# A change to a kernel

A Trainium2 kernel in Tile. Each change is traced through the code before it is run; then its result is given, and at the end why.

## The inputs

From the reference program:

~~~python
kernel_name = 'mk_decoder_preln_d2_seqx_r4_3a4373'
~~~

The reference program's inputs, by name, type and shape:

~~~text
x: float32 [16, 112, 256]
ctx_1024: float32 [16, 375, 256]
L0_attn_Wq: float32 [256, 256]
L0_attn_bq: float32 [256]
L0_attn_Wk: float32 [256, 256]
L0_attn_bk: float32 [256]
L0_attn_Wv: float32 [256, 256]
L0_attn_bv: float32 [256]
L0_attn_Wo: float32 [256, 256]
L0_attn_bo: float32 [256]
L0_xattn_W_Q: float32 [256, 256]
L0_xattn_b_Q: float32 [256]
L0_xattn_W_K: float32 [256, 256]
L0_xattn_b_K: float32 [256]
L0_xattn_W_V: float32 [256, 256]
L0_xattn_b_V: float32 [256]
L0_xattn_W_O: float32 [256, 256]
L0_xattn_b_O: float32 [256]
L0_ffn_gate_w: float32 [256, 16]
L0_ffn_gate_b: float32 [16]
L0_ffn_shared_wg: float32 [256, 128]
L0_ffn_shared_wu: float32 [256, 128]
L0_ffn_shared_wd: float32 [128, 256]
L0_ffn_experts_wg: float32 [16, 256, 128]
L0_ffn_experts_wu: float32 [16, 256, 128]
L0_ffn_experts_wd: float32 [16, 128, 256]
L1_attn_W_qkv: float32 [256, 3072]
L1_attn_W_out: float32 [1024, 256]
L1_xattn_g1: float32 [256]
L1_xattn_b1: float32 [256]
L1_xattn_g2: float32 [256]
L1_xattn_b2: float32 [256]
L1_xattn_Wq: float32 [256, 512]
L1_xattn_Wkv: float32 [256, 1024]
L1_xattn_Wout: float32 [512, 256]
L1_xattn_bout: float32 [256]
L1_ffn_router_w: float32 [256, 8]
L1_ffn_router_b: float32 [8]
L1_ffn_w_c_fc: float32 [8, 256, 1024]
L1_ffn_b_c_fc: float32 [8, 1, 1024]
L1_ffn_w_gate: float32 [8, 256, 1024]
L1_ffn_b_gate: float32 [8, 1, 1024]
L1_ffn_w_c_proj: float32 [8, 1024, 256]
L1_ffn_b_c_proj: float32 [8, 1, 256]
~~~

## The kernel

This version passes the check below. Parts that the changes do not touch are left out, as marked.

~~~python
from contextlib import ExitStack
import numpy as np
import concourse.bass as bass
import concourse.tile as tile
from concourse import mybir
from concourse._compat import with_exitstack
F32 = mybir.dt.float32
U32 = mybir.dt.uint32
AF = mybir.ActivationFunctionType
ALU = mybir.AluOpType
AX = mybir.AxisListType
PSUM = bass.MemoryType.PSUM
DRAM = bass.MemoryType.DRAM
B, L, D = 16, 112, 256
S = 375
KC = 125
NKC = S // KC
NT = B * L
E0 = 16
BLK = 128
NB0 = (2 * NT + E0 * (BLK - 1)) // BLK
E1, CAP, HF = 8, 33, 1024
NSLOT = B * CAP
EPS_LN = 1e-5
EPS_Z = 1e-6
BIG = 1e30
def _constants():
# ... lines 28 to 34 left out
    block = np.concatenate(
        [p[:, None] // 16 == np.arange(128)[None, :] // 16, p[:, None] // 16 == half[None, :]], axis=1
    )
    rows = lambda r: np.broadcast_to(np.asarray(r, np.float32)[None, :], (128, len(r)))
    parts = {
        "ident": np.eye(128),
        "tok": tok,
        "parity": np.stack([even * 0.25, ~even * 0.25], axis=1),
        "block": block,
        "before": p[:, None] < np.arange(L)[None, :],
        "ones": np.ones((128, 128)),
        "rev16": rows(E0 - np.arange(E0)),
        "rev8": rows(E1 - np.arange(E1)),
        "io8": rows(np.arange(E1)),
        "slots": rows(np.arange(E1 * CAP)),
        "base": rows(CAP * np.arange(B)),
        "sincos": rows(np.concatenate([sin, cos])),
        "one16": (p[:, None] % 32 == 16),
        "later": np.concatenate(
# ... lines 54 to 57 left out
            ],
            axis=1,
        ),
        "same": p[:, None] % E0 == np.arange(E0)[None, :],
        "full": rows(BLK * np.arange(NT // BLK)),
        "lower": rows((np.arange(E0)[None, :] < np.arange(E0)[:, None]).ravel()),
        "io_blk": rows(np.arange(NB0)),
        "row_id": 2 * p[:, None] + np.concatenate([2 * L * np.arange(B) + k for k in range(2)])[None, :],
        "none_id": 2 * NT + p[:, None],
    }
    at, out, o = {}, [], 0
    for name, a in parts.items():
        at[name] = (o, a.shape[1])
        out.append(np.asarray(a, np.float32))
        o += a.shape[1]
    return np.ascontiguousarray(np.concatenate(out, axis=1)), at
CONSTS, CONST_AT = _constants()
@with_exitstack
def tile_decoder(ctx: ExitStack, tc: tile.TileContext, t: dict, out: bass.AP):
    nc = tc.nc
    def pool(stack, name, bufs, **kw):
        return stack.enter_context(tc.tile_pool(name=name, bufs=bufs, **kw))
    cp = pool(ctx, "const", 1)
    xp = pool(ctx, "x", 1)
    sm = pool(ctx, "small", 3)
    wp = pool(ctx, "w", 1)
    ps = {}
    def psum_pools(singles=False):
        stack = ExitStack()
        kw = dict(space=PSUM, reuse_waits="tile")
        if singles:
            ps["T"] = ps["M"] = pool(stack, "psB", 8, **kw), "B"
        else:
            ps["S"] = pool(stack, "psS", 2, **kw), "S"
            ps["T"] = pool(stack, "psT", 2, **kw), "T"
            ps["M"] = pool(stack, "psM", 2, **kw), "M"
        return stack
    banks = psum_pools()
    dr = pool(ctx, "dram", 1, space=DRAM)
    def pair():
        return ps["S"][0].tile([128, 2, 512], F32, tag=ps["S"][1], name="pS")
    def bankT():
        return ps["T"][0].tile([128, 512], F32, tag=ps["T"][1], name="pT")
    def bankM():
        return ps["M"][0].tile([128, 512], F32, tag=ps["M"][1], name="pM")
    mm = nc.tensor.matmul
    def mm_sum(o, terms):
        for i, (l, r) in enumerate(terms):
            mm(o, l, r, start=(i == 0), stop=(i == len(terms) - 1))
    def bcast(ap, n):
        return ap.unsqueeze(len(ap.shape)).to_broadcast(list(ap.shape) + [n])
    def over(ap, n):
        return ap.unsqueeze(1).to_broadcast([ap.shape[0], n, ap.shape[1]])
    x = xp.tile([L, B, D], F32, tag="x", name="x_res")
    xnT = xp.tile([128, 2, NT], F32, tag="xnT", name="xnT")
    for g in range(4):
        nc.sync.dma_start(x[:, 4 * g : 4 * g + 4, :], t["x"][4 * g : 4 * g + 4].rearrange("b l d -> l b d"))
    call = cp.tile([128, CONSTS.shape[1]], F32, tag="call", name="call")
    first = CONST_AT["later"][0]
    nc.scalar.dma_start(call[:, :first], t["consts"][:, :first])
    def const(name, p=128):
        o, n = CONST_AT[name]
        return call[:p, o : o + n]
    ident = const("ident")
    ones = const("ones")
    eps = cp.tile([128, 1], F32, tag="eps", name="eps")
    nc.gpsimd.memset(eps, EPS_LN)
    power = cp.tile([128, B * NKC], F32, tag="power", name="power")
    nc.gpsimd.memset(power, -0.5)
    def rows_of(w):
        return w.rearrange("(c p) n -> p c n", p=128)
    WR = 6144
    w_all = wp.tile([128, 3 * WR], F32, tag="w", name="w_all")
    def load_w(at, parts):
        views, o = [], at
        for w in parts:
            c, k = w.shape[0] // 128, w.shape[1]
            v = w_all[:, o : o + c * k].rearrange("p (c n) -> p c n", c=c)
            nc.sync.dma_start(v, rows_of(w))
            views.append(v)
            o += c * k
        return views
    w_attn0 = load_w(2 * WR, [t["L0_attn_Wq"], t["L0_attn_Wk"], t["L0_attn_Wv"], t["L0_attn_Wo"]])
    bqkv = cp.tile([L, 3, D], F32, tag="bqkv", name="bqkv")
    for i, n in enumerate(("bq", "bk", "bv")):
        nc.gpsimd.dma_start(bqkv[:, i, :], t[f"L0_attn_{n}"].partition_broadcast(L))
    bV = cp.tile([KC, D], F32, tag="bV", name="bV")
    nc.gpsimd.dma_start(bV, t["L0_xattn_b_V"].partition_broadcast(KC))
    gate_b = cp.tile([L, E0], F32, tag="gate_b", name="gate_b")
    nc.gpsimd.dma_start(gate_b, t["L0_ffn_gate_b"].partition_broadcast(L))
    router_b = cp.tile([L, E1], F32, tag="router_b", name="router_b")
    nc.gpsimd.dma_start(router_b, t["L1_ffn_router_b"].partition_broadcast(L))
    gate_w = cp.tile([128, 2, E0], F32, tag="gate_w", name="gate_w")
    nc.gpsimd.dma_start(gate_w, rows_of(t["L0_ffn_gate_w"]))
    router_w = cp.tile([128, 2, E1], F32, tag="router_w", name="router_w")
    nc.gpsimd.dma_start(router_w, rows_of(t["L1_ffn_router_w"]))
    row_b = cp.tile([128, 3 * D], F32, tag="row_b", name="row_b")
    nc.gpsimd.memset(row_b, 0.0)
    for i, n in enumerate(("L0_attn_bo", "L0_xattn_b_O", "L1_xattn_bout")):
        nc.gpsimd.dma_start(row_b[0:1, i * D : (i + 1) * D], t[n].unsqueeze(0))
    def row_bias(i, m, rows=row_b):
        return (ones[:, :m], rows[:, i * D : (i + 1) * D])
    n_v = 12 + E1 * HF // 128
    vs_ = ExitStack()
    vp = pool(vs_, "vrows", 1)
    vrow = vp.tile([n_v, 128], F32, tag="vrow", name="vrow")
    for i, n in enumerate(
        ("L0_xattn_b_Q", "L0_xattn_b_K", "L1_xattn_g1", "L1_xattn_b1", "L1_xattn_g2", "L1_xattn_b2")
    ):
        nc.gpsimd.dma_start(vrow[2 * i : 2 * i + 2, :], t[n].rearrange("(r c) -> r c", c=128))
    nc.gpsimd.dma_start(vrow[12:, :], t["L1_ffn_b_c_fc"].rearrange("e o (r c) -> (e o r) c", c=128))
    grow = vp.tile([n_v - 12, 128], F32, tag="grow", name="grow")
    nc.gpsimd.dma_start(grow, t["L1_ffn_b_gate"].rearrange("e o (r c) -> (e o r) c", c=128))
    vT = cp.tile([128, 2 * n_v - 12], F32, tag="vT", name="vT")
    pv = bankT()
    nc.tensor.transpose(pv[:, :n_v], vrow, ident[:n_v, :n_v])
    nc.tensor.transpose(pv[:, n_v : 2 * n_v - 12], grow, ident[: n_v - 12, : n_v - 12])
    nc.vector.tensor_copy(vT, pv[:, : 2 * n_v - 12])
    vs_.close()
    def vec(i):
        return vT[:, i : i + 1]
    cmv = cp.tile([KC, B * NKC, 2], F32, tag="cmv", name="cmv")
    def load_ctx(lp, b):
        cx = lp.tile([KC, NKC, D], F32, tag="cx", name="cx", bufs=2)
        nc.sync.dma_start(cx, t["ctx_1024"][b].rearrange("(c p) d -> p c d", p=KC))
        return cx
    w_xattn0 = load_w(2 * WR + 2048, [t[f"L0_xattn_W_{n}"] for n in "QKVO"])
    def rstd_of(mv, shape, tag):
        r = sm.tile(shape, F32, tag=f"rstd{tag}", name="rstd", bufs=2)
        nc.scalar.activation(r, mv[:, :, 1], AF.Sqrt, bias=eps[: shape[0]], scale=1.0)
        nc.vector.reciprocal(r, r)
        return r
    def stats_of(mv, src):
        st = sm.tile([src.shape[0], 6], F32, tag=f"st{src.shape[0]}", name="st", bufs=4)
        nc.vector.bn_stats(st, src)
        nc.vector.bn_aggr(mv, st)
    def normed(dst, src, mv, r):
        nc.vector.tensor_scalar(dst, src, mv, r, ALU.subtract, ALU.mult)
    def layernorm(lp, keep=None, also=None, affine=None):
        mv = sm.tile([L, B, 2], F32, tag="mv", name="mv", bufs=2)
# ... lines 198 to 200 left out
        for g in range(4):
            xn = keep[:, 4 * g : 4 * g + 4, :] if keep is not None else lp.tile([L, 4, D], F32, tag="xn", name="xn")
# ... lines 203 to 207 left out
            if affine is not None:
                mv2 = sm.tile([L, 4, 2], F32, tag="mv2", name="mv2", bufs=2)
# ... lines 210 to 214 left out
            for c in range(2):
                pt = bankT()
                for i in range(4):
                    nc.tensor.transpose(
                        pt[:, i * L : (i + 1) * L], xn[:, i, c * 128 : (c + 1) * 128], ident[:L, :L]
                    )
                dst = xnT[:, c, g * 4 * L : (g + 1) * 4 * L]
                if affine is not None:
                    nc.scalar.activation(
                        dst, pt[:, : 4 * L], AF.Identity, bias=vec(affine[1] + c), scale=vec(affine[0] + c)
                    )
                elif c == 0:
                    nc.vector.tensor_copy(dst, pt[:, : 4 * L])
                else:
                    nc.scalar.copy(dst, pt[:, : 4 * L])
    def rstd_pow(r, var):
        nc.gpsimd.tensor_scalar(r, var, EPS_LN, None, ALU.add)
        nc.gpsimd.tensor_tensor(r, r, power[: r.shape[0], : r.shape[1]], ALU.pow)
    def norm_one(lp, b, keep=None, affine=None, dst=None):
        if keep is None:
            mv = sm.tile([L, 2], F32, tag="nmv", name="nmv", bufs=4)
            r = sm.tile([L, 1], F32, tag="nr", name="nr", bufs=4)
        else:
            mv, r = keep[0][:, b, :], keep[1][:, b : b + 1]
        xn = lp.tile([L, D], F32, tag="xn", name="xn", bufs=3) if dst is None else dst
        stats_of(mv, x[:, b, :])
        rstd_pow(r, mv[:, 1:2])
        normed(xn, x[:, b, :], mv[:, 0:1], r)
        if affine is not None:
            mv2 = sm.tile([L, 2], F32, tag="nmv", name="nmv", bufs=4)
            r2 = sm.tile([L, 1], F32, tag="nr", name="nr", bufs=4)
            stats_of(mv2, xn)
            rstd_pow(r2, mv2[:, 1:2])
            normed(xn, xn, mv2[:, 0:1], r2)
        def to_xnT():
# ... lines 250 to 266 left out
    def xT(c, b, n=1):
        return xnT[:, c, b * L : (b + n) * L]
    def top_two(lp, v, n, rev):
        bn = lambda name: lp.tile([L, B, n], F32, tag=f"tt_{name}", name=name, bufs=1)
        b1 = lambda name: lp.tile([L, B], F32, tag=f"tt_{name}", name=name, bufs=1)
        got = []
        cur = v
        for k in range(2):
            m, at, oh = b1(f"m{k}"), b1(f"at{k}"), bn(f"oh{k}")
            eq = bn("eq")
            nc.vector.tensor_reduce(m, cur, AX.X, ALU.max)
# ... lines 278 to 293 left out
    def logits_of(lp, w, bias, n):
        pl = bankM()
        for b in range(B):
            mm_sum(pl[:L, b * n : (b + 1) * n], [(xT(c, b), w[:, c, :]) for c in range(2)])
        lg = lp.tile([L, B, n], F32, tag="lg", name="lg", bufs=1)
        nc.vector.tensor_tensor(
            lg, pl[:L, : B * n].rearrange("p (b n) -> p b n", n=n), over(bias, B), ALU.add
        )
        return lg
    with ExitStack() as ph:
        lp = pool(ph, "a0", 2)
        l1 = pool(ph, "a0one", 1)
        wq, wk, wv, wo = w_attn0
        attnT = l1.tile([128, 2, L, B], F32, tag="attnT", name="attnT")
# ... lines 308 to 311 left out
        def part1(b):
# ... lines 313 to 316 left out
            qk = lp.tile([L, 32, 16], F32, tag="qk", name="qk", bufs=3)
            qkf = qk.rearrange("p h d -> p (h d)")
            nc.vector.tensor_tensor(qkf, ps[:L, 0, :], bqkv[:, 0:2, :].rearrange("p i d -> p (i d)"), ALU.add)
            va = lp.tile([L, 2, 136], F32, tag="va", name="va", bufs=3)
# ... lines 321 to 327 left out
            top = sm.tile([L, 32], F32, tag="a0top", name="top")
# ... lines 329 to 331 left out
            tot = sm.tile([L, 32], F32, tag="a0tot", name="tot")
# ... lines 333 to 336 left out
        def part2(b, qk, va):
            q = qk[:, :16, :].rearrange("p h d -> p (h d)")
            k = qk[:, 16:, :].rearrange("p h d -> p (h d)")
            kf = lp.tile([L, 4, D], F32, tag="kf", name="kf")
            ck = lp.tile([L, D], F32, tag="ck", name="ck")
            nc.vector.tensor_scalar(ck, k, -1.0, 1.0, ALU.mult, ALU.add)
            for i, src in enumerate((k, ck)):
                nc.vector.tensor_scalar(kf[:, 2 * i, :], src, sin_p, None, ALU.mult)
                nc.vector.tensor_scalar(kf[:, 2 * i + 1, :], src, cos_p, None, ALU.mult)
            pq = bankT()
            for hf in range(2):
                nc.tensor.transpose(pq[:, hf * L : (hf + 1) * L], q[:, hf * 128 : (hf + 1) * 128], ident[:L, :L])
            pq3 = pq[:, : 2 * L].rearrange("p (h l) -> p h l", l=L)
            qf = lp.tile([128, 2, 4, L], F32, tag="qf", name="qf")
            cq = lp.tile([128, 2, L], F32, tag="cq", name="cq")
            nc.scalar.activation(cq, pq3, AF.Copy, bias=1.0, scale=-1.0)
            for s in range(2):
                nc.vector.tensor_tensor(qf[:, :, s, :], pq3, over(sc[:, s, :], 2), ALU.mult)
                nc.gpsimd.tensor_tensor(qf[:, :, 2 + s, :], cq, over(sc[:, s, :], 2), ALU.mult)
            kv = lp.tile([128, 2, 4, 136], F32, tag="kv", name="kv")
            for hf in range(2):
# ... lines 358 to 367 left out
                for br in range(2):
                    nc.vector.tensor_tensor(
                        kv[:, hf, 2 * br : 2 * br + 2, :],
                        pk[:, br, :272].rearrange("p (s n) -> p s n", s=2),
                        over(block, 2),
                        ALU.mult,
                    )
            return qf, kv
        def part3(b, qf, kv):
# ... lines 377 to 384 left out
            z = sm.tile([L, 2, 2, 8], F32, tag="z", name="z")
            nc.vector.tensor_scalar(z, o4[:, :, :, 128:], EPS_Z, None, ALU.max)
            nc.vector.reciprocal(z, z)
            a = lp.tile([L, 2, D], F32, tag="a", name="a")
            for br in range(2):
                nc.vector.tensor_tensor(
                    a[:, br, :].rearrange("p (h g m) -> p h g m", h=2, m=16),
                    o4[:, br, :, :128].rearrange("p h (g m) -> p h g m", m=16),
                    bcast(z[:, br], 16),
                    ALU.mult,
                )
            nc.gpsimd.tensor_add(a[:, 0, :], a[:, 0, :], a[:, 1, :])
# ... lines 397 to 420 left out
    for c in range(2):
        for i, n in enumerate(("wg", "wu")):
            o = c * 256 + i * 128
            nc.scalar.dma_start(
# ... lines 425 to 428 left out
    w_sh = w_all[:, 2 * WR + 4096 : 2 * WR + 4864]
    for i, n in enumerate(("wg", "wu")):
        nc.scalar.dma_start(
            w_sh[:, i * 256 : (i + 1) * 256].rearrange("p (c n) -> p c n", c=2), rows_of(t[f"L0_ffn_shared_{n}"])
        )
    nc.scalar.dma_start(w_sh[:, 512:], t["L0_ffn_shared_wd"])
    nc.scalar.dma_start(call[:, first:], t["consts"][:, first:])
    RW = D + 2
    f0s = ExitStack()
    f0 = pool(f0s, "f0keep", 1)
    xrow = f0.tile([L, B, RW], F32, tag="xrow", name="xrow")
    lg = f0.tile([L, B, E0], F32, tag="lg", name="lg")
    fill = f0.tile([128, RW], F32, tag="fill", name="fill")
    xg = dr.tile([NB0 * BLK, RW], F32, tag="xg", name="xg")
    yo = dr.tile([2 * NT + BLK, D], F32, tag="yo", name="yo")
    nc.gpsimd.memset(fill, 0.0)
    nc.gpsimd.tensor_copy(fill[:, D : D + 1], const("none_id"))
    nc.scalar.dma_start(
        xg.rearrange("(j p) d -> p j d", p=BLK), fill.unsqueeze(1).to_broadcast([128, NB0, RW])
    )
    def swiglu(sp, pg, pu, n):
        sg = sp.tile([128, n], F32, tag=f"sg{n}", name="sg", bufs=3)
        nc.scalar.activation(sg, pg, AF.Silu)
        nc.vector.tensor_tensor(sg, sg, pu, ALU.mult)
        return sg
    with ExitStack() as ph:
        layernorm(pool(ph, "x0n", 2))
    with ExitStack() as ph:
        lp = pool(ph, "x0", 2)
        l1 = pool(ph, "x0one", 1)
        wq, wk, wv, wo = w_xattn0
        NQ = 4
        bank = bankT
        twice = lambda shape, name: [l1.tile(shape, F32, tag=f"{name}{i}", name=f"{name}{i}") for i in range(2)]
        kz, qz = twice([128, NQ, S], "kz"), twice([128, NQ, L], "qz")
        va, mx = twice([KC, NKC, 16, 32], "va"), twice([L, NQ, 4, 32], "mx")
        one16 = const("one16")
        for i in range(2):
# ... lines 467 to 473 left out
            )
        def spread(dst, src):
            for g in range(NQ):
                for i in range(4):
                    p = 64 * (g % 2) + 16 * i
                    nc.sync.dma_start(dst[32 * i : 32 * i + 16, g, :], src[p : p + 16, g // 2, :])
        cTs = {}
        cxs = {b: load_ctx(lp, b) for b in range(2)}
        def prep(b, part):
            if part == 0:
                if b + 2 < B:
                    cxs[b + 2] = load_ctx(lp, b + 2)
                cT = lp.tile([128, 2, S], F32, tag="cT", name="cT", bufs=1)
                for c in range(2):
                    pt = bank()
                    for j in range(NKC):
                        nc.tensor.transpose(
                            pt[:, j * KC : (j + 1) * KC],
                            cxs[b][:, j, c * 128 : (c + 1) * 128],
                            ident[:KC, :KC],
                        )
                    nc.scalar.copy(cT[:, c, :], pt[:, :S])
                cTs[b] = cT
                qn = lp.tile([128, 2, L], F32, tag="qn", name="qn", bufs=1)
# ... lines 498 to 503 left out
                for hf in range(2):
                    nc.vector.tensor_scalar(
                        qn[:, hf, :], pq[:, hf * L : (hf + 1) * L], vec(hf), 0.25, ALU.add, ALU.mult
                    )
                spread(qz[b % 2], qn)
            if part == 1:
                cT = cTs[b]
                kn = lp.tile([128, 2, S], F32, tag="kn", name="kn", bufs=1)
# ... lines 512 to 516 left out
            if part == 2:
                cT = cTs.pop(b)
                for j in range(NKC):
                    pv = bank()
                    mm_sum(pv[:KC, :D], [(cT[:, c, j * KC : (j + 1) * KC], wv[:, c, :]) for c in range(2)])
                    nc.vector.tensor_tensor(
                        va[b % 2][:, j, :, :16],
                        pv[:KC, :D].rearrange("p (h d) -> p h d", d=16),
                        bV.rearrange("p (h d) -> p h d", d=16),
                        ALU.add,
                    )
                cx = cxs.pop(b)
                for j in range(NKC):
                    stats_of(cmv[:, b * NKC + j, :], cx[:, j, :])
        def scores(b, g):
            ps = [bank() for _ in range(4)]
            for i in range(4):
                r = slice(32 * i, 32 * i + 32)
                mm(ps[i][:L, :S], qz[b % 2][r, g, :], kz[b % 2][r, g, :], start=True, stop=True)
            for i in range(4):
                nc.vector.tensor_reduce(
                    mx[b % 2][:, g, i, 16:17], ps[i][:L, :S], AX.X, ALU.max, negate=True
                )
        def shifted(b, g):
            pm = bank()
            nc.tensor.transpose(pm[:, :L], mx[b % 2][:, g].rearrange("p i e -> p (i e)"), ident[:L, :L])
            qm = lp.tile([128, L], F32, tag="qm", name="qm")
            nc.vector.tensor_tensor(qm, pm[:, :L], qz[b % 2][:, g, :], ALU.add)
            return qm
        def weights(b, g, qm):
            pw = [bank() for _ in range(4)]
            for j in range(NKC):
                for i in range(4):
                    r = slice(32 * i, 32 * i + 32)
                    mm(
                        pw[i][:KC, j * L : (j + 1) * L],
                        kz[b % 2][r, g, j * KC : (j + 1) * KC],
                        qm[r, :],
                        start=True,
                        stop=True,
                    )
            pr = lp.tile([KC, 4, NKC * L], F32, tag="pr", name="pr")
            for i in range(4):
                nc.scalar.activation(pr[:, i, :], pw[i][:KC, : NKC * L], AF.Exp)
            return pr
        oqs, os_ = {}, {}
        def values(b, g, pr):
            po = bank()
            for j in range(NKC):
                for i in range(4):
                    mm(
# ... lines 568 to 570 left out
                        start=(j == 0),
                        stop=(j == NKC - 1),
                    )
            if g == 0:
                oqs[b] = lp.tile([128, NQ, L], F32, tag="oq", name="oq")
            nc.scalar.copy(oqs[b][:, g, :], po[:, :L])
        def divide(b):
# ... lines 578 to 582 left out
            rd = sm.tile([L, 16], F32, tag="rd0", name="rd", bufs=2)
            nc.vector.reciprocal(rd, p3[:, :, 16])
            o = lp.tile([L, D], F32, tag="o", name="o")
            nc.vector.tensor_tensor(
                o.rearrange("p (h d) -> p h d", d=16), p3[:, :, :16], bcast(rd, 16), ALU.mult
            )
            os_[b] = o
        def out_T(b):
            o = os_.pop(b)
            oT = lp.tile([128, 2, L], F32, tag="oT", name="oT")
            pt = bank()
            for c in range(2):
                nc.tensor.transpose(pt[:, c * L : (c + 1) * L], o[:, c * 128 : (c + 1) * 128], ident[:L, :L])
            nc.scalar.copy(oT, pt[:, : 2 * L].rearrange("p (c l) -> p c l", l=L))
            return oT
        def out_proj(b, oT):
            po = bank()
            mm_sum(po[:L, :D], [(oT[:, c, :], wo[:, c, :]) for c in range(2)] + [row_bias(1, L)])
            nc.vector.tensor_add(x[:, b, :], x[:, b, :], po[:L, :D])
            late.append(norm_one(None, b, dst=xrow[:, b, :D]))
            nc.gpsimd.tensor_add(x[:, b, :], x[:, b, :], xrow[:, b, :D])
        late = []
        def logits(b):
            pl = bank()
            mm_sum(pl[:L, :E0], [(xT(c, b), gate_w[:, c, :]) for c in range(2)])
            nc.vector.tensor_tensor(lg[:, b, :], pl[:L, :E0], gate_b, ALU.add)
        def shared_up(g):
            pg, pu = bank(), bank()
            for i, p in enumerate((pg, pu)):
                mm_sum(
                    p[:, : 4 * L],
                    [(w_sh[:, i * 256 + c * 128 : i * 256 + (c + 1) * 128], xT(c, 4 * g, 4)) for c in range(2)],
                )
            return swiglu(lp, pg[:, : 4 * L], pu[:, : 4 * L], 4 * L)
        def shared_down(g, act):
            for j in range(2):
                po = bank()
                for i in range(2):
                    a = (2 * j + i) * L
                    mm(po[:L, i * D : (i + 1) * D], act[:, a : a + L], w_sh[:, 512:], start=True, stop=True)
                b = 4 * g + 2 * j
                xb = x[:, b : b + 2, :].rearrange("p b d -> p (b d)")
                nc.vector.tensor_add(xb, xb, po[:L, :])
        with tc.manual_schedule(engines={mybir.EngineType.PE}):
            for part in range(3):
                prep(0, part)
# ... lines 629 to 669 left out
    with ExitStack() as ph:
        lp = pool(ph, "f0", 2)
        l1 = pool(ph, "f0one", 1)
        bank = bankT
        one = lambda shape, name: l1.tile(shape, F32, tag=name, name=name)
        with tc.manual_schedule(engines={mybir.EngineType.PE}):
# ... lines 676 to 695 left out
            mm_sum(pn[:L, :E0], [(cnt[:, i, :], const("same")) for i in range(2)])
            nt = one([L, E0, NT // BLK], "nt")
            nc.vector.tensor_tensor(
                nt, over(const("full", L), E0), bcast(pn[:L, :E0], NT // BLK), ALU.is_lt
            )
            nb, sb, end = one([L, E0], "nb"), one([L, E0], "sb"), one([L, E0], "end")
            nc.vector.tensor_reduce(nb, nt, AX.X, ALU.add)
            lo = one([L, E0, E0], "lo")
            nc.vector.tensor_tensor(
                lo, const("lower", L).rearrange("p (e f) -> p e f", f=E0), over(nb, E0), ALU.mult
            )
            nc.vector.tensor_reduce(sb, lo, AX.X, ALU.add)
            pos = one([L, B, E0], "pos")
            nc.vector.scalar_tensor_tensor(
                pos, over(sb, B), float(BLK), pr[:L, : B * E0].rearrange("p (b n) -> p b n", n=E0), ALU.mult, ALU.add
            )
            slots = []
            for k, o in enumerate((oh0, oh1)):
                at, su = one([L, B], f"at{k}"), l1.tile([L, B], U32, tag=f"su{k}", name=f"su{k}")
                nc.vector.tensor_tensor(o, o, pos, ALU.mult)
                nc.vector.tensor_reduce(at, o, AX.X, ALU.add)
                nc.vector.tensor_copy(su, at)
                slots.append(su)
            tot = one([L, B], "tot")
            meta = one([L, 2, B, 2], "meta")
            nc.vector.tensor_add(tot, v0, v1)
            nc.vector.reciprocal(tot, tot)
            nc.vector.tensor_copy(meta[:, :, :, 0], const("row_id", L).rearrange("p (k b) -> p k b", k=2))
            for k, v in enumerate((v0, v1)):
                nc.vector.tensor_mul(meta[:, k, :, 1], v, tot)
            nc.vector.tensor_add(end, sb, nb)
            eb = l1.tile([1, NB0, E0], F32, tag="eb", name="eb")
            nc.vector.tensor_tensor(
                eb, over(end[:1], NB0), bcast(const("io_blk", 1), E0), ALU.is_le
            )
            ebs = l1.tile([1, NB0], F32, tag="ebs", name="ebs")
            nc.vector.tensor_reduce(ebs, eb, AX.X, ALU.add)
            nc.vector.tensor_scalar(ebs, ebs, float(E0 - 1), 768.0, ALU.min, ALU.mult)
            ebi = l1.tile([1, NB0], U32, tag="ebi", name="ebi")
            nc.vector.tensor_copy(ebi, ebs)
            for k in range(2):
                for g in range(4):
                    nc.vector.tensor_copy(xrow[:, 4 * g : 4 * g + 4, D:], meta[:, k, 4 * g : 4 * g + 4, :])
                    for b in range(4 * g, 4 * g + 4):
                        nc.gpsimd.indirect_dma_start(
                            out=xg[:, :],
                            out_offset=bass.IndirectOffsetOnAxis(ap=slots[k][:, b : b + 1], axis=0),
                            in_=xrow[:, b, :],
                            in_offset=None,
                        )
            xbs, xTs, cols, acts, aTs = {}, {}, {}, {}, {}
            def fetch(j):
                if j < NB0:
                    xbs[j] = lp.tile([BLK, RW], F32, tag="xb", name="xb", bufs=8)
                    nc.sync.dma_start(xbs[j], xg[j * BLK : (j + 1) * BLK, :])
            def turn(j):
                pt = bank()
                for c in range(2):
                    nc.tensor.transpose(pt[:, c * BLK : (c + 1) * BLK], xbs[j][:, c * 128 : (c + 1) * 128], ident)
                xTs[j] = lp.tile([128, 2 * BLK], F32, tag="bxT", name="bxT", bufs=3)
                nc.vector.tensor_copy(xTs[j], pt[:, : 2 * BLK])
            def up(j):
                cols[j] = nc.tensor.value_load(ebi[0:1, j : j + 1], min_val=0, max_val=(E0 - 1) * 768)
                xt = xTs.pop(j)
                pu = bank()
                mm_sum(
                    pu[:, :256],
                    [(xt[:, c * BLK : (c + 1) * BLK], ew[:, bass.ds(cols[j] + c * 256, 256)]) for c in range(2)],
                )
                acts[j] = swiglu(lp, pu[:, :128], pu[:, 128:256], 128)
            def turn_act(j):
                pt = bank()
                nc.tensor.transpose(pt[:, :BLK], acts.pop(j), ident)
                aTs[j] = lp.tile([128, BLK], F32, tag="aT", name="aT", bufs=3)
                nc.scalar.copy(aTs[j], pt[:, :BLK])
            def down(j):
                xb = xbs.pop(j)
                po = bank()
                mm(po[:, :D], aTs.pop(j), ew[:, bass.ds(cols.pop(j) + 512, D)], start=True, stop=True)
                os_ = lp.tile([BLK, D], F32, tag="os", name="os", bufs=4)
                nc.scalar.activation(os_, po[:, :D], AF.Copy, scale=xb[:, D + 1 : D + 2])
                to = lp.tile([BLK, 1], U32, tag="to", name="to", bufs=4)
                nc.vector.tensor_copy(to, xb[:, D : D + 1])
                nc.gpsimd.indirect_dma_start(
                    out=yo[:, :],
                    out_offset=bass.IndirectOffsetOnAxis(ap=to[:, 0:1], axis=0),
                    in_=os_[:, :],
                    in_offset=None,
                )
            for j in range(5):
                fetch(j)
            for n in range(NB0 + 3):
                if n < NB0:
                    fetch(n + 5)
                    turn(n)
                if 0 <= n - 1 < NB0:
                    up(n - 1)
                if 0 <= n - 2 < NB0:
                    turn_act(n - 2)
                if 0 <= n - 3:
                    down(n - 3)
    f0s.close()
    w_xattn1 = load_w(0, [t[f"L1_{n}"] for n in ("xattn_Wq", "xattn_Wkv", "xattn_Wout", "attn_W_out")])
    def load_ffn1(e):
        return load_w(
            (e + 1) % 3 * WR, [t["L1_ffn_w_c_fc"][e], t["L1_ffn_w_gate"][e], t["L1_ffn_w_c_proj"][e]]
        )
    w_ffn1 = {}
    mv1 = cp.tile([L, B, 2], F32, tag="mv1", name="mv1")
    r1 = cp.tile([L, B], F32, tag="r1", name="r1")
    with ExitStack() as ph:
        lp = pool(ph, "a1", 2)
        w_q, w_k, w_v = w_qkv
        wq, wkv, wo, w_o = w_xattn1
        bank = bankT
        bout = lp.tile([L, D], F32, tag="bout", name="bout", bufs=1)
        nc.gpsimd.dma_start(bout, t["L1_xattn_bout"].partition_broadcast(L))
        cr = lp.tile([KC, B * NKC], F32, tag="cr", name="cr", bufs=1)
        rstd_pow(cr, cmv[:, :, 1])
        rows = lambda k: slice(64 * k, 64 * k + 64)
        late = []
        def evac(n, dst, src):
            if n % 2:
                nc.scalar.copy(dst, src)
            else:
                nc.vector.tensor_copy(dst, src)
        def project(oT, w, n_c, b, **ln):
            po = bank()
            mm_sum(po[:L, :D], [(oT[:, c, :], w[:, c, :]) for c in range(n_c)])
            nc.vector.tensor_add(x[:, b, :], x[:, b, :], po[:L, :D])
            late.append(norm_one(lp, b, **ln))
        qk1, v1 = {}, {}
        def pieces1(g):
            p, u = g // 2, g % 2
            def qk_piece(i, m0):
                if (i, m0) == (0, 0):
                    qk1[g] = lp.tile([128, 2, 4, 2 * L], F32, tag="qk", name="qk")
                w = w_q if i == 0 else w_k
                pq = bank()
                for m in range(2):
# ... lines 836 to 839 left out
                    )
                src = pq[:, : 4 * L].rearrange("p (m l) -> p m l", m=2)
                dst = qk1[g][:, i, m0 : m0 + 2, :]
                if i == 0:
                    nc.scalar.mul(dst, src, 0.125)
                else:
                    nc.vector.tensor_copy(dst, src)
            def v_piece(i):
                if i == 0:
                    v1[g] = lp.tile([L, 2, 512], F32, tag="v", name="v")
                pv = bank()
                mm_sum(pv[:L, :], [(xT(c, 2 * p + i), w_v[:, c, u * 512 : (u + 1) * 512]) for c in range(2)])
                evac(1, v1[g][:, i, :], pv[:L, :])
# ... lines 853 to 855 left out
        def scores1(g, i):
            ps = [bank() for _ in range(2)]
            for s in range(4):
                for k in range(2):
                    q, kk = (qk1[g][rows(k), j, s, i * L : (i + 1) * L] for j in range(2))
                    mm(ps[k][:L, s * L : (s + 1) * L], q, kk, start=True, stop=True)
            top = sm.tile([L, 2, 4], F32, tag="top1", name="top", bufs=2)
            pr = lp.tile([L, 2, 4, L], F32, tag="pr", name="pr")
# ... lines 864 to 869 left out
            den = sm.tile([L, 2, 4], F32, tag="den1", name="den", bufs=2)
            nc.vector.tensor_reduce(den, pr, AX.X, ALU.add)
            nc.vector.reciprocal(den, den)
            for k in range(2):
                nc.gpsimd.tensor_tensor(pr[:, k], pr[:, k], bcast(den[:, k, :], L), ALU.mult)
            return pr
        def turned1(pr):
            pT = lp.tile([L, 2, 4, L], F32, tag="pT", name="pT")
            for k in range(2):
                pt = bank()
                for s in range(4):
                    nc.tensor.transpose(pt[:L, s * L : (s + 1) * L], pr[:, k, s, :], ident[:L, :L])
                evac(k, pT[:, k].rearrange("p s l -> p (s l)"), pt[:L, : 4 * L])
            return pT
        oT1 = {}
        def values1(g, i, pT):
            b, u = 2 * (g // 2) + i, g % 2
            if u == 0:
                oT1[b] = lp.tile([128, 8, L], F32, tag="oT", name="oT", bufs=2)
            po = bank()
            for s in range(4):
                for k in range(2):
                    h = 2 * s + k
                    mm(
                        po[rows(k), s * L : (s + 1) * L],
                        v1[g][:, i, h * 64 : (h + 1) * 64],
                        pT[:, k, s, :],
# ... lines 897 to 903 left out
        def fetch(b):
            if b < B:
                cxs[b] = load_ctx(lp, b)
        def c_piece(b, c):
            if c == 0:
                fetch(b + 2)
                for j in range(NKC):
                    n = b * NKC + j
                    normed(cxs[b][:, j, :], cxs[b][:, j, :], cmv[:, n, 0:1], cr[:, n : n + 1])
                cTs[b] = lp.tile([128, 2, S], F32, tag="cT", name="cT", bufs=1)
            pt = bank()
            for j in range(NKC):
                nc.tensor.transpose(
                    pt[:, j * KC : (j + 1) * KC], cxs[b][:, j, c * 128 : (c + 1) * 128], ident[:KC, :KC]
                )
            nc.scalar.activation(cTs[b][:, c, :], pt[:, :S], AF.Identity, bias=vec(10 + c), scale=vec(8 + c))
        def k_piece(b, m):
            if m == 0:
                kTs[b] = lp.tile([128, 4, S], F32, tag="qk", name="kt")
            pk = bank()
            mm_sum(pk[:, :S], [(wkv[:, c, m * 128 : (m + 1) * 128], cTs[b][:, c, :]) for c in range(2)])
            nc.scalar.copy(kTs[b][:, m, :], pk[:, :S])
        def v_piece(b, j):
            if j == 0:
                vs[b] = lp.tile([KC, NKC, 512], F32, tag="v", name="vt")
            pv = bank()
            mm_sum(pv[:KC, :], [(cTs[b][:, c, j * KC : (j + 1) * KC], wkv[:, c, 512:]) for c in range(2)])
            nc.vector.tensor_copy(vs[b][:, j, :], pv[:KC, :])
        def q_piece(g, m):
            if m == 0:
                qTs[g] = lp.tile([128, 4, 4 * L], F32, tag="qt", name="qt")
            pq = bank()
            mm_sum(pq[:, : 4 * L], [(wq[:, c, m * 128 : (m + 1) * 128], xT(c, 4 * g, 4)) for c in range(2)])
            nc.scalar.mul(qTs[g][:, m, :], pq[:, : 4 * L], 0.125)
        def scores(b, u):
            ps = [bank() for _ in range(4)]
            for s in range(2):
                for k in range(2):
                    m = 2 * u + s
                    mm(
                        ps[2 * s + k][:L, :S],
                        qTs[b // 4][rows(k), m, (b % 4) * L : (b % 4 + 1) * L],
                        kTs[b][rows(k), m, :],
                        start=True,
                        stop=True,
                    )
            top = sm.tile([L, 4], F32, tag="top2", name="top", bufs=2)
            den = sm.tile([L, 4], F32, tag="den2", name="den", bufs=2)
            pr = lp.tile([L, 4, S], F32, tag="pr", name="pr")
            for i in range(4):
                nc.vector.tensor_reduce(top[:, i : i + 1], ps[i][:L, :S], AX.X, ALU.max, negate=True)
                nc.scalar.activation(
                    pr[:, i, :],
                    ps[i][:L, :S],
                    AF.Exp,
                    bias=top[:, i : i + 1],
                    scale=1.0,
                    accum_out=den[:, i : i + 1],
                )
                if i % 2:
                    nc.vector.reciprocal(den[:, i - 1 : i + 1], den[:, i - 1 : i + 1])
                    for n in (i - 1, i):
                        nc.gpsimd.tensor_scalar(pr[:, n, :], pr[:, n, :], den[:, n : n + 1], None, ALU.mult)
            return pr
        def turned(pr):
            pT = lp.tile([KC, 12, L], F32, tag="pT", name="pT")
            for q in range(3):
                pt = bank()
                for n in range(4 * q, 4 * q + 4):
                    i, j = n // 3, n % 3
                    nc.tensor.transpose(
                        pt[:KC, (n % 4) * L : (n % 4 + 1) * L], pr[:, i, j * KC : (j + 1) * KC], ident[:L, :L]
                    )
                evac(q, pT[:, 4 * q : 4 * q + 4, :].rearrange("p n l -> p (n l)"), pt[:KC, : 4 * L])
            return pT
        oT2 = {}
        def values(b, u, pT):
            if u == 0:
                oT2[b] = lp.tile([128, 4, L], F32, tag="oT", name="oT", bufs=2)
            po = bank()
            for s in range(2):
                for j in range(NKC):
                    for k in range(2):
                        h = 4 * u + 2 * s + k
                        mm(
                            po[rows(k), s * L : (s + 1) * L],
                            vs[b][:, j, h * 64 : (h + 1) * 64],
                            pT[:, 3 * (2 * s + k) + j, :],
                            start=(j == 0),
                            stop=(j == NKC - 1),
                        )
            nc.vector.tensor_copy(
                oT2[b][:, 2 * u : 2 * u + 2, :].rearrange("p s l -> p (s l)"), po[:, : 2 * L]
            )
        def do(ps):
            for f in ps:
                f()
        def flush(n):
            while len(late) > n:
                late.pop(0)()
        def combine(b):
            yb = lp.tile([L, 2, D], F32, tag="yb", name="yb", bufs=2)
            nc.sync.dma_start(yb, yo[2 * L * b : 2 * L * (b + 1), :].rearrange("(l k) d -> l k d", k=2))
            for k in range(2):
                nc.vector.tensor_add(x[:, b, :], x[:, b, :], yb[:, k, :])
        w_ffn1[0] = load_ffn1(0)
        G = B
        x1_first = (
            [lambda c=c: c_piece(0, c) for c in range(2)]
            + [lambda m=m: q_piece(0, m) for m in range(4)]
            + [lambda m=m: k_piece(0, m) for m in range(4)]
            + [lambda j=j: v_piece(0, j) for j in range(3)]
        )
        with tc.manual_schedule(engines={mybir.EngineType.PE}):
            for b in range(4):
                combine(b)
                late.append(norm_one(lp, b))
            flush(0)
            todo = [f for g in range(G) for f in pieces1(g)]
# ... lines 1023 to 1027 left out
            units = [(g, i) for g in range(G) for i in range(2)]
            for n, (g, i) in enumerate(units):
                nxt = scores1(*units[n + 1]) if n + 1 < len(units) else None
                pT = turned1(pr)
                flush(0)
                if n % 2 == 0 and n // 2 + 4 < B:
                    combine(n // 2 + 4)
                    late.append(norm_one(lp, n // 2 + 4))
                if n and units[n - 1][0] % 2:
                    b = 2 * (units[n - 1][0] // 2) + units[n - 1][1]
# ... lines 1038 to 1048 left out
            units = [(b, u) for b in range(B) for u in range(2)]
            for n, (b, u) in enumerate(units):
                pT = turned(pr)
                pr = scores(*units[n + 1]) if n + 1 < len(units) else None
# ... lines 1053 to 1083 left out
    with ExitStack() as ph:
        l1 = pool(ph, "f1one", 1)
        lp = pool(ph, "f1", 2)
        eo = dr.tile([E1 * NSLOT, D], F32, tag="eo", name="eo")
        lg = logits_of(l1, router_w, router_b, E1)
        (oh0, v0), (oh1, v1) = top_two(l1, lg, E1, const("rev8", L))
        b1 = lambda name: l1.tile([L, B], F32, tag=name, name=name)
# ... lines 1091 to 1099 left out
        before = const("before", L)
        mm_sum(pc[:L, 0, : B * E1], [(before, oh[0])])
        mm_sum(pc[:L, 1, : B * E1], [(before, oh[1]), (ones[:L, :L], oh[0])])
        tmp = l1.tile([L, B, E1], F32, tag="tmp", name="tmp")
        slot, row = [], []
        for k in range(2):
# ... lines 1106 to 1115 left out
            r = l1.tile([L, B], U32, tag=f"r{k}", name=f"r{k}")
# ... lines 1117 to 1122 left out
        einT = l1.tile([128, 2, E1, NSLOT], F32, tag="einT", name="einT")
        slots = const("slots", L)
        for b in range(B):
            dm = lp.tile([L, E1 * CAP], F32, tag="dm", name="dm")
            d1 = lp.tile([L, E1 * CAP], F32, tag="d1", name="d1")
            nc.vector.tensor_scalar(d1, slots, slot[0][:, b : b + 1], None, ALU.is_equal)
            nc.vector.scalar_tensor_tensor(dm, slots, slot[1][:, b : b + 1], d1, ALU.is_equal, ALU.add)
            xn = lp.tile([L, D], F32, tag="xn", name="xn")
# ... lines 1131 to 1142 left out
        NJ = HF // 128
        def hidden(e, j, hT):
            wf, wg, _ = w_ffn1[e]
            for s in range(2):
# ... lines 1147 to 1155 left out
                gt = lp.tile([128, half], F32, tag="gt", name="gt", bufs=2)
# ... lines 1157 to 1166 left out
        def outputs(e, hT):
            wo = w_ffn1[e][2]
            be = lp.tile([128, D], F32, tag="be", name="be")
            nc.gpsimd.dma_start(be, t["L1_ffn_b_c_proj"][e, 0].partition_broadcast(128))
            s0 = 0
            for n in (106, 106, 106, 106, 104):
# ... lines 1173 to 1175 left out
                os_ = lp.tile([128, D], F32, tag="os", name="os", bufs=3)
# ... lines 1177 to 1180 left out
        for e in range(E1):
            hT = lp.tile([128, NJ, NSLOT], F32, tag="hT", name="hT")
# ... lines 1183 to 1190 left out
        for b in range(B):
            for k in range(2):
                got = lp.tile([L, D], F32, tag="got", name="got", bufs=4)
# ... lines 1194 to 1204 left out
_OUTS = [((B, L, D), "float32")]
def kernel(**inputs):
# ... lines 1207 to 1213 left out
    for name, a in laid.items():
        a = np.ascontiguousarray(a)
        arrays[f"in_{name}_dram"] = a
        args[name] = nc.dram_tensor(f"in_{name}_dram", a.shape, mybir.dt.from_np(a.dtype), kind="ExternalInput").ap()
    outs = [
        nc.dram_tensor(f"out_{i}_dram", shape, mybir.dt.from_np(np.dtype(dtype)), kind="ExternalOutput").ap()
# ... lines 1220 to 1226 left out
~~~

## The check

Each version is built for the chip and then run in the instruction-level simulator with its race detector on. The run must end, and the outputs must be finite and agree with the reference within bounds. A version can fail by a data race, a semaphore race, a deadlock, NaN or inf, wrong values, a read of memory that it has not written, or a refusal by the build. The simulator fills memory that was never written with NaN and refuses most reads of bytes that still belong to an earlier tile. Tile gives a tile its slot at its first write; tiles of one tag take their slots in the order in which the code first writes them, while other ready work may be reordered; a deadlock over slots is found when the kernel is built.

## Change 1, to the kernel above

~~~diff
--- before.py
+++ after.py
@@ -122,7 +122,7 @@
     ones = const("ones")
     eps = cp.tile([128, 1], F32, tag="eps", name="eps")
     nc.gpsimd.memset(eps, EPS_LN)
-    power = cp.tile([128, B * NKC], F32, tag="power", name="power")
+    power = cp.tile([128, NKC], F32, tag="power", name="power")
     nc.gpsimd.memset(power, -0.5)
     def rows_of(w):
         return w.rearrange("(c p) n -> p c n", p=128)
@@ -151,9 +151,9 @@
     nc.gpsimd.dma_start(gate_w, rows_of(t["L0_ffn_gate_w"]))
     router_w = cp.tile([128, 2, E1], F32, tag="router_w", name="router_w")
     nc.gpsimd.dma_start(router_w, rows_of(t["L1_ffn_router_w"]))
-    row_b = cp.tile([128, 3 * D], F32, tag="row_b", name="row_b")
+    row_b = cp.tile([128, 2 * D], F32, tag="row_b", name="row_b")
     nc.gpsimd.memset(row_b, 0.0)
-    for i, n in enumerate(("L0_attn_bo", "L0_xattn_b_O", "L1_xattn_bout")):
+    for i, n in enumerate(("L0_attn_bo", "L0_xattn_b_O")):
         nc.gpsimd.dma_start(row_b[0:1, i * D : (i + 1) * D], t[n].unsqueeze(0))
     def row_bias(i, m, rows=row_b):
         return (ones[:, :m], rows[:, i * D : (i + 1) * D])
@@ -177,6 +177,7 @@
     def vec(i):
         return vT[:, i : i + 1]
     cmv = cp.tile([KC, B * NKC, 2], F32, tag="cmv", name="cmv")
+    cr = cp.tile([KC, B * NKC], F32, tag="cr", name="cr")
     def load_ctx(lp, b):
         cx = lp.tile([KC, NKC, D], F32, tag="cx", name="cx", bufs=2)
         nc.sync.dma_start(cx, t["ctx_1024"][b].rearrange("(c p) d -> p c d", p=KC))
@@ -528,6 +529,7 @@
                 cx = cxs.pop(b)
                 for j in range(NKC):
                     stats_of(cmv[:, b * NKC + j, :], cx[:, j, :])
+                rstd_pow(cr[:, b * NKC : (b + 1) * NKC], cmv[:, b * NKC : (b + 1) * NKC, 1])
         def scores(b, g):
             ps = [bank() for _ in range(4)]
             for i in range(4):
@@ -733,16 +735,21 @@
             nc.vector.tensor_scalar(ebs, ebs, float(E0 - 1), 768.0, ALU.min, ALU.mult)
             ebi = l1.tile([1, NB0], U32, tag="ebi", name="ebi")
             nc.vector.tensor_copy(ebi, ebs)
+            def scatter(group, dst, at, src):
+                i = nc.gpsimd.indirect_dma_start(
+                    out=dst[:, :],
+                    out_offset=bass.IndirectOffsetOnAxis(ap=at, axis=0),
+                    in_=src,
+                    in_offset=None,
+                ).ins
+                tc.declare_no_dep(i, group=group, reason="rows of their own")
+                tc.add_to_no_dep_group(group, i)
+                return i
             for k in range(2):
                 for g in range(4):
                     nc.vector.tensor_copy(xrow[:, 4 * g : 4 * g + 4, D:], meta[:, k, 4 * g : 4 * g + 4, :])
                     for b in range(4 * g, 4 * g + 4):
-                        nc.gpsimd.indirect_dma_start(
-                            out=xg[:, :],
-                            out_offset=bass.IndirectOffsetOnAxis(ap=slots[k][:, b : b + 1], axis=0),
-                            in_=xrow[:, b, :],
-                            in_offset=None,
-                        )
+                        scatter("xg", xg, slots[k][:, b : b + 1], xrow[:, b, :])
             xbs, xTs, cols, acts, aTs = {}, {}, {}, {}, {}
             def fetch(j):
                 if j < NB0:
@@ -776,12 +783,7 @@
                 nc.scalar.activation(os_, po[:, :D], AF.Copy, scale=xb[:, D + 1 : D + 2])
                 to = lp.tile([BLK, 1], U32, tag="to", name="to", bufs=4)
                 nc.vector.tensor_copy(to, xb[:, D : D + 1])
-                nc.gpsimd.indirect_dma_start(
-                    out=yo[:, :],
-                    out_offset=bass.IndirectOffsetOnAxis(ap=to[:, 0:1], axis=0),
-                    in_=os_[:, :],
-                    in_offset=None,
-                )
+                scatter("yo", yo, to[:, 0:1], os_[:, :])
             for j in range(5):
                 fetch(j)
             for n in range(NB0 + 3):
@@ -810,8 +812,6 @@
         bank = bankT
         bout = lp.tile([L, D], F32, tag="bout", name="bout", bufs=1)
         nc.gpsimd.dma_start(bout, t["L1_xattn_bout"].partition_broadcast(L))
-        cr = lp.tile([KC, B * NKC], F32, tag="cr", name="cr", bufs=1)
-        rstd_pow(cr, cmv[:, :, 1])
         rows = lambda k: slice(64 * k, 64 * k + 64)
         late = []
         def evac(n, dst, src):
~~~

### Trace

1. The hunks, in order.
- `power` shrinks from [128, 48] to [128, 3] in pool `const`.
- `row_b` shrinks from 768 to 512 columns, and the load of `L1_xattn_bout` into it goes.
- `cr` [125, 48] becomes a `const` tile, 192 bytes per partition.
- `prep` part 2 gains a `rstd_pow` on three columns of `cr` and `cmv`, two GpSimd instructions.
- New `scatter`: an indirect DMA, then `declare_no_dep` and `add_to_no_dep_group`. It serves the 32 writes into `xg`.
- `down` uses `scatter` with group "yo".
- The phase `a1` tile `cr` and its `rstd_pow` go.

2. Is `power` wide enough? The read is `power[: r.shape[0], : r.shape[1]]`. `norm_one` passes `r` of [112, 1], one column. The new call passes [125, 3], three columns. The 48-column call is the one removed. `layernorm` is partly left out. Three columns cover every printed call, and `nc.gpsimd.memset(power, -0.5)` writes all three.

3. Does anything read `row_b` columns 512 to 767? The printed call is `row_bias(1, L)`, columns 256 to 511, still loaded from `L0_xattn_b_O`. Phase `a1` loads `L1_xattn_bout` into its own tile `bout`, and `project` has no bias term. Lines 397 to 420 and 1053 to 1083 are left out. No printed line passes index 2.

4. Is `cr` written before it is read? For b = 0 the call writes columns 0 to 2, for b = 7 columns 21 to 23, for b = 15 columns 45 to 47. Each follows the three `stats_of(cmv[:, b * NKC + j, :], ...)` that write the variances it reads, and Tile tracks that VectorE to GpSimd dependency. The input `cmv[:, .., 1]` is [125, 3] with step 2, fp32, in SBUF, which GpSimd can reach. `cr`, `cmv` and `power` all start at partition 0, so each Q7 core reads only its own partitions. The reader `cr[:, n : n + 1]` in `c_piece` resolves to the outer `cr`, with n up to 47. The loop calling `prep(b, 2)` for b above 0 is left out, but it fills `cmv` for the same b, so `cr` has the coverage that `cmv` has. `manual_schedule` names only PE. The GpSimd neighbours are `rstd_pow` in `norm_one` and the `tensor_add` in `out_proj`, on other tiles.

5. Space: `power` frees 160 bytes (its 12 bytes are padded to 32), `row_b` frees 1024, `cr` adds 192 to `const`, and `a1` loses 192. The net is a decrease everywhere.

6. Which waits go with the groups? Before the change each scatter named all of `xg[:, :]` or `yo[:, :]`, so each was ordered after the one before. Now `declare_no_dep(i, group=group)` drops the edges from a scatter to the earlier members of its group. Non-members keep theirs: the fill DMA into `xg`, `fetch`, `combine`, and the copies into `xrow`, `os_`, `to`. The Trainium skill does not say how the two calls treat their arguments. The trace follows their names.

7. Does the dropped edge expose `xrow`? The k = 1 copy into `xrow[:, 4g:4g+4, D:]` overwrites what the k = 0 scatters read. That copy is a VectorE instruction outside the group, so it waits for those four scatters. A k = 1 scatter of group g then follows the k = 0 scatters of the same g. Scatters only read `xrow` and `slots`, so a dropped edge between two readers costs nothing.

8. Are the `xg` rows disjoint? NT = 1792, NB0 = (3584 + 16·127) // 128 = 43, so `xg` has 5504 rows. A slot is `sb·128 + pr`. `nb` counts the j with `128·j < pn`, the blocks an expert needs, and `sb` is the exclusive prefix over experts. With counts 200 and 250 for experts 0 and 1, nb = 2, 2 and sb = 0, 2, giving rows 0 to 199 and 256 to 505. The rank `pr` is left out. One `pos` serves both choices, indexed by token and expert, and a token's two choices name different experts. With one rank per token and expert, each of the 3584 pairs has its own row. The printed lines show no shared row.

9. Are the `yo` rows disjoint? `to` is copied from `xb[:, D : D + 1]`. For a row written by a scatter this is `row_id` = 2p + 224b + k, from 0 to 3583, unique per token and choice. For a row no scatter wrote, it is the fill: `fill[:, D : D + 1]` holds `none_id` = 3584 + p, and `fill.unsqueeze(1).to_broadcast([128, NB0, RW])` gives every block j the same value at partition p. Inside one DMA the indices are unique, since p differs. Across DMAs they repeat.

10. How many repeat? 5504 − 3584 = 1920 rows are padding, spread over 128 target rows 3584 to 3711, which averages 15 writes per row. So repeats are certain for any routing. Concretely, each expert's last block ends in padding unless its count is a multiple of 128, so p = 127 sends row 3711 from each such block. The used blocks number about 28 plus half a block per expert, near 36, so blocks near 36 to 42 are all padding. Then `down(41)` and `down(42)` each write all of `yo[3584:3712]`. The reason "rows of their own" is false for these rows.

11. Does anything else order two such scatters? `os` and `to` have `bufs=4`. The activation writing `os_` for block j + 4 waits for scatter j to release the slot, so scatter j + 4 follows scatter j. Blocks j + 1 to j + 3 use other slots: 41 takes slot 1, 42 takes slot 2. `xb` has 8 slots and is read by the activation and the copy, not by the scatter. Both DMAs come from GpSimd, but the Trainium skill's page "DMA: Bandwidth & Descriptors" states that two DMAs through one engine or queue are not ordered, and only a wait on the completion semaphore orders them. With the edge dropped, scatters 41 and 42 write the same DRAM bytes with nothing between them.

12. Do values change? `combine(b)` reads `yo[224b : 224(b+1)]`, up to row 3583 for b = 15, and waits on the scatters as a non-member. Rows 3584 and above are not read there. Padding rows carry zero input and zero weight, so `os_` is zero. The output would stay right, and the defect is the unordered write pair alone.

13. Weighing. Steps 2 to 5 close on printed lines, with left-out callers of `row_bias` and `rstd_pow` as a small risk of a refusal. The `xg` group shows no overlap. The `yo` group has write-after-write overlaps on rows 3584 to 3711 for any routing, and adjacent trailing blocks are unordered on every schedule. A pass would need the detector to honour the declaration or to ignore indirect writes. The forecast is a data race in DRAM on `yo`, between neighbouring scatters of `down`.

Verdict before the run: it fails with a data race (chance of passing: 30 in 100).

### Result

The version failed with a data race.

~~~text
RaceCondition: Single-core race (core 0)
WRITE(yo_1521) without proper synchronization with prior op WRITE(yo_1521) that updates DMASW3_49 to 112, but this WRITE only waited on DMASW3_49 >= 96. Both are SDMA packets (numbered per (queue, engine) ring, over the whole run, in the order their producers registered them): prior is packet #51 on SWDGE queue 0 (qPoolDynamic) engine 8; current is packet #53 on SWDGE queue 0 (qPoolDynamic) engine 8: same ring (engine 8), but no packet from #51 up to (not including) #53 carries DMB or WB, and a bit on the later packet itself orders nothing before it. Remedy: DMB or WB on the earlier packet (or [cut]
Prior Instruction I-7286 :  PL DMACopy wait:S[Activation_49]>=472 out=[dt.float32@yo_1521_set:[[256, 3712], [1, 256]]] in=[dt.float32@os_7280_set:[[256, 128], [1, 256]], dt.uint32@to_7282_set:[[1, 128], [1, 1]], R[Pool_last_index_7284]] queue=qPoolDynamic mode=Copy oob_is_err=True cce_op=AluOpType.bypass single_packet=False ant_dge_precooked=False  update:S[DMASW3_49]+=16
Current Instruction I-7356 :  PL DMACopy wait:S[Activation_49]>=478 out=[dt.float32@yo_1521_set:[[256, 3712], [1, 256]]] in=[dt.float32@os_7350_set:[[256, 128], [1, 256]], dt.uint32@to_7352_set:[[1, 128], [1, 1]], R[Pool_last_index_7354]] queue=qPoolDynamic mode=Copy oob_is_err=True cce_op=AluOpType.bypass single_packet=False ant_dge_precooked=False  update:S[DMASW5_49]+=16
~~~

## Trying a fix

Steps 9 to 11 found it: I-7286 and I-7356 are two `yo` scatters of `down`, and the second waits only for `DMASW3_49` at 96, not 112. Padding needs sink rows of its own per block; `xg` has none shared. The message's remedy is cut.

~~~diff
--- before.py
+++ after.py
@@ -442,5 +442,5 @@
     fill = f0.tile([128, RW], F32, tag="fill", name="fill")
     xg = dr.tile([NB0 * BLK, RW], F32, tag="xg", name="xg")
-    yo = dr.tile([2 * NT + BLK, D], F32, tag="yo", name="yo")
+    yo = dr.tile([2 * NT + NB0 * BLK, D], F32, tag="yo", name="yo")
     nc.gpsimd.memset(fill, 0.0)
     nc.gpsimd.tensor_copy(fill[:, D : D + 1], const("none_id"))
@@ -783,5 +783,8 @@
                 nc.scalar.activation(os_, po[:, :D], AF.Copy, scale=xb[:, D + 1 : D + 2])
                 to = lp.tile([BLK, 1], U32, tag="to", name="to", bufs=4)
-                nc.vector.tensor_copy(to, xb[:, D : D + 1])
+                sink = lp.tile([BLK, 1], F32, tag="sink", name="sink", bufs=4)
+                nc.vector.tensor_scalar(sink, xb[:, D : D + 1], float(2 * NT), float(j * BLK), ALU.is_ge, ALU.mult)
+                nc.vector.tensor_add(sink, sink, xb[:, D : D + 1])
+                nc.vector.tensor_copy(to, sink)
                 scatter("yo", yo, to[:, 0:1], os_[:, :])
             for j in range(5):
~~~

Real ids stay below 3584; padding in block j goes to 3584 + 128j + p, at most 9087, inside the 9088 rows of `yo`. All ids are exact in fp32, so no two scatters share a row. The `xg` scatters raised no report under the same declaration, which suggests that actual rows are compared. The risks are `combine`, which must still wait for every scatter, and the small new tile. A pass is likely. Chance of passing: 84 in 100.

The patched version passed the check.

The patched version passed, so the run reports no race and right values; it was not run on a chip. It cures the fault: each padding row of a block has a sink row of its own, and both groups stay declared. It costs 5376 more rows of `yo` and two more VectorE instructions per block. "`xg` has none shared" rests on the left-out rank `pr`; the run reports nothing against it.

## Why change 1 failed

The deciding rule: within one ring a later write is not ordered after an earlier one, and nothing is ordered across engines. The Trainium skill's page "DMA: Bandwidth & Descriptors" agrees. The passing kernel had the repeats too, and Tile's write-after-write edge protected them; the declaration dropped that edge.

By the printed code both overlapping writes carry zeros into rows that `combine` does not read, so only the checker objects (not run on a chip).

The trace in hindsight. Steps 9 to 11 decided it, and they hold: `none_id` repeats in every block that has padding rows, and `bufs=4` leaves nearer scatters unordered.

The example pair, blocks 41 and 42, need not be the reported one, and step 10's "near 36" is an estimate. The reported scatters look two blocks apart, not neighbours as step 13 forecast: the loop issues three ScalarE instructions per block, and the wait on `Activation_49` moves from 472 to 478. The failure settles step 13's doubt: the detector follows indirect writes and does not excuse the declared group.

Step 8 rested on the left-out rank `pr`, and steps 2 to 4 on left-out callers; the patched version ran to the end with no report there. Steps 6 and 12 took it that `fetch` and `combine` still wait on every group member. The patched version adds no wait for them and passed, so the run reports no unordered read there; it does not show a wait on every member. "The output would stay right" was said of the failing version, which stopped at the race, so that is not run.

To carry over. Before declaring indirect scatters into one tensor independent, list every value the index tile can hold across all the DMAs, including the filler index of padding rows. A dummy row reused by several DMAs is a write-after-write pair that a shared queue does not order; a wait on the earlier DMA's completion cures it, and so do dummy rows of its own for each DMA.
